# A change to a kernel

A Trainium2 kernel in raw Bass. Each change is traced through the code before it is run; then its result is given, and at the end why.

## The inputs

The reference program's inputs, by name, type and shape:

~~~text
x: float32 [16, 512, 256]
ctx_1024: float32 [16, 1601, 256]
mask_BxS2_bk0: bool [16, 1601]
L0_xattn_Wq: float32 [256, 256]
L0_xattn_Wkv: float32 [256, 512]
L0_xattn_Wp: float32 [256, 256]
L0_xattn_bp: float32 [256]
L0_xattn_ln_g: float32 [16]
L0_xattn_ln_b: float32 [16]
L0_ffn_U1: float32 [256, 64]
L0_ffn_V1: float32 [64, 1024]
L0_ffn_b1: float32 [1024]
L0_ffn_U2: float32 [1024, 64]
L0_ffn_V2: float32 [64, 256]
L0_ffn_b2: float32 [256]
L1_xattn_Wq: float32 [256, 16]
L1_xattn_bq: float32 [16]
L1_xattn_Wk: float32 [256, 16]
L1_xattn_bk: float32 [16]
L1_xattn_Wv: float32 [256, 16]
L1_xattn_bv: float32 [16]
L1_xattn_Wout: float32 [256, 256]
L1_xattn_bout: float32 [256]
L1_ffn_phi: float32 [256, 64, 32]
L1_ffn_W: float32 [64, 256, 256]
L1_ffn_b: float32 [64, 256]
~~~

## The kernel

This version passes the check below. Parts that the changes do not touch are left out, as marked.

~~~python
from contextlib import ExitStack
import concourse.bass as bass
from concourse import mybir
ALU = mybir.AluOpType
ACT = mybir.ActivationFunctionType
AX = mybir.AxisListType
F32 = mybir.dt.float32
BF16 = mybir.dt.bfloat16
I32 = mybir.dt.int32
P = 128
B, S, D = 16, 512, 256
NK = 1601
QT = S // P
KC = -(-NK // P)
KL = NK - (KC - 1) * P
H, HD = 16, 16
HG = 4
G = H // HG
NP = 6 * HD
NR = NP + 3
# ... lines 21 to 23 left out
A1 = 16
NS, SP_, NE = 2048, 32, 64
# ... lines 26 to 30 left out
STEPS = G * KC
GELU_C = 0.7978845608028654
GELU_A = 0.044715
def key_rows(c):
    return P if c < KC - 1 else KL
# ... lines 36 to 46 left out
    at = []
# ... lines 48 to 50 left out
    for i, label in enumerate(HEAD_BANK):
        head[label] = i * HEAD_PACE
    head["X", 4, 0] += 2.0
    for label, pos in head.items():
# ... lines 55 to 63 left out
    for label, pos in head.items():
# ... lines 65 to 144 left out
    for pos, _, of, label in sorted(at):
# ... lines 146 to 149 left out
SIGNALS = {
    "T": ("h_full", "h_free"), "K": ("h_full", "h_free"), "Q": ("h_full", "h_free"), "kv1": ("h_full", "h_free"),
    "X": ("h_full", "h_free", "pl_ready"), "ssq": ("ssq_done",), "kn": ("kn_ready",),
    "ln0v": ("ln0_var",), "ln0a": ("xn0_ready",),
    "attnT": ("t_mm", "t_act"), "proj": ("t_mm",), "v2": ("t_mm",), "xT": ("t_mm", "t_act"), "u1": ("t_mm", "t_act"),
    "V1": ("t_mm", "t_act"), "gpre": ("g_pre",), "gtanh": ("g_tanh",), "gpost": ("g_post",), "U2": ("t_mm",),
# ... lines 156 to 162 stand in the diff
    name = label[0]
    if name == "ld":
        return [(f"cin_loaded{label[1] % 2}", 16)]
# ... lines 166 to 174 left out
    value, at = {}, {}
    for it in range(-2, B + 1):
# ... lines 177 to 196 left out
def at(name, b, *label):
    return AT[(name, b) + label]
# ... lines 199 to 208 left out
def ring_uses():
# ... lines 210 to 221 left out
    last = {2: None, 3: None, 7: None}
    ring, homes, back = {}, [], {}
# ... lines 224 to 232 left out
        last[home] = i
        ring[use] = i
    return ring, homes, [(u, k) for u, k in order]
RING, HOMES, RING_ORDER = ring_uses()
def lent_until(b):
    return max(i for i, (_, k) in enumerate(RING_ORDER) if HOMES[i][0] == 7 and k < STEPS * (b + 1) + 38)
def layers(nc, x, ctx_in, mask, w, x3_d, xn_d, xnT_d, y_d, out):
    with ExitStack() as keep:
# ... lines 241 to 257 stand in the diff
        bank = [psum[:, i, :] for i in range(8)]
        S_BANK, V_BANK, H_BANK, T_BANK = (0, 1), 4, 5, (6, 7)
        k_d = nc.dram_tensor("k_planes", (B, 2, P, 3, NK), BF16, kind="Internal").ap()
# ... lines 261 to 263 left out
        wq = sb("wq", [P, 2, D])
        wkv = sb("wkv", [P, 2, 2 * D])
# ... lines 266 to 273 left out
        bq = sb("bq", [A1, 1])
        bkv = sb("bkv", [P, 1])
        sel = sb("sel", [P, P])
        wst = sb("wst", [P, D + 1])
# ... lines 278 to 280 left out
        gcol = sb("gcol", [P, 1])
        bcol = sb("bcol", [P, 1])
        mean_w = sb("mean_w", [P, 4, H])
        maskb = sb("maskb", [P, KC, B])
        cin = sb("cin", [P, 2, 4, D])
        cT = sb("cT", [P, 2, 2, S])
        kraw = sb("kraw", [P, 2, 4, D])
        sq = sb("sq", [P, 4, D])
        ssq = sb("ssq", [P, 4, H])
# ... lines 290 to 294 left out
        xk = sb("xk", [P, 2, S])
# ... lines 296 to 305 stand in the diff
        nr = sb("nr", [HG * QT, P])
        o_sb = sb("o_sb", [P, S])
        rec = sb("rec", [P, QT * HG])
        attn = sb("attn", [P, QT, D])
        xw = sb("xw", [P, QT, D])
        xn = sb("xn", [P, QT, D])
        xnT = sb("xnT", [P, 2, S])
        bst = sb("bst", [P, QT, 6])
        mv = sb("mv", [P, QT, 2])
        rs = sb("rs", [P, QT])
        pT = sb("pT", [P, S])
        hx = sb("hx", [P, 4, S])
        g_a = sb("g_a", [P, S])
        gt = sb("gt", [P, S])
        kv1T = sb("kv1T", [P, NK])
        kva = sb("kva", [P, KC, 3 * A1])
# ... lines 322 to 324 left out
        qa = sb("qa", [P, QT, P])
        ksum = sb("ksum", [P, 4, 4])
        onec = sb("onec", [A1, 1])
        qvar = sb("qvar", [P, QT])
        sg = sb("sg", [P, QT])
        powers = sb("powers", [P, 3])
        rs3 = sb("rs3", [P, QT])
# ... lines 332 to 337 stand in the diff
        setup_pool = sem("setup_pool")
        setup_pe = sem("setup_pe")
# ... lines 340 to 342 left out
        h_full = sem("h_full")
        h_free = sem("h_free")
        ssq_done = sem("ssq_done")
        kn_ready = sem("kn_ready")
        pl_ready = sem("pl_ready")
# ... lines 348 to 357 left out
        s_full = sem("s_full")
        s_exp = sem("s_exp")
        pv_mm = sem("pv_mm")
# ... lines 361 to 364 left out
        based = sem("based")
        t_mm = sem("t_mm")
        t_act = sem("t_act")
# ... lines 368 to 373 stand in the diff
        g_post = sem("g_post")
# ... lines 375 to 377 left out
        sc_inv = sem("sc_inv")
# ... lines 379 to 384 stand in the diff
                if 0 <= b < B and label[0] in steps:
                    steps[label[0]](b, *label[1:])
        def alone(it, steps):
            for s in range(STEPS):
                for place in range(3):
                    woven_steps(it, steps, s, place)
        block = st.enter_context(nc.Block())
# ... lines 392 to 399 stand in the diff
                (u2[:, :, :], w["L0_ffn_U2"].rearrange("(k p) n -> p k n", p=P)),
# ... lines 401 to 410 left out
            ]
# ... lines 412 to 426 stand in the diff
                prev = {0: (b - 1, 4, 0), 1: (b - 1, 3, 1), 2: (b, 0, 1), 3: (b, 1, 1), 4: (b, 2, 1)}[n]
                if prev[0] >= 0:
                    sp.wait_ge(h_full, at("h_full", prev[0], "T", *prev[1:]))
                if n == 1:
                    sp.dma_start(cin[:, i, :, :], x[b].rearrange("(t p) d -> p t d", p=P)).then_inc(cin_loaded[i], 16)
                elif n == 4:
                    sp.dma_start(cin[0:KL, i, 0, :], ctx_d[b, (KC - 1) * P:NK, :]).then_inc(cin_loaded[i], 16)
# ... lines 434 to 482 left out
            def load_tail(b):
# ... lines 484 to 489 left out
                for r in (0, 64):
                    sp.dma_start(kv1T[r:r + 32, 0:3 * S].rearrange("a (x n) -> a x n", n=P),
                                 kv1_d[b, 0:3].rearrange("i (j a) n -> a (i j) n", j=4)).then_inc(kv1_loaded, 16)
                    sp.dma_start(kv1T[r:r + 32, 3 * S:NK], kv1_d[b, 3][0:32, 0:NK - 3 * S]).then_inc(kv1_loaded, 16)
            def store_tail(b):
                sp.wait_ge(t_dve, at("t_dve", b, "res", 3, QT - 1))
                sp.dma_start(x3_d[b].rearrange("(p t) d -> p t d", t=QT), xw[:, :, :]).then_inc(x_stored, 16)
                sp.wait_ge(xn_ready, at("xn_ready", b, "lna", 3))
                sp.dma_start(xn_d[b].rearrange("(p t) d -> p t d", t=QT), xn[:, :, :]).then_inc(x_stored, 16)
                sp.wait_ge(t_act, at("t_act", b, "xT", 3, 1))
                sp.dma_start(xnT_d[b], xnT[:, :, :]).then_inc(x_stored, 16)
            def load_maxima(n):
                sp.wait_ge(nm_ready, n + 1)
# ... lines 503 to 513 stand in the diff
                for s in range(STEPS):
                    n, c = b * G + s // KC, s % KC
                    if c == MAX_STEP + 1 and n + 1 < B * G:
# ... lines 517 to 524 stand in the diff
            pool.wait_ge(ident_made, 1)
# ... lines 526 to 539 stand in the diff
                ins.then_inc(pool_step, 1)
                pool.wait_ge(pool_step, count[0])
            def first_norm(b):
                pool.wait_ge(ln0_var, at("ln0_var", b, "ln0v"))
                link(pool.tensor_scalar(rs0[:, :], mv0[:, :, 1], EPS, None, ALU.add))
                link(pool.tensor_tensor(rs0[:, :], rs0[:, :], powers[:, 0:1].broadcast_to((P, QT)), ALU.pow))
                for t in range(QT):
                    ins = pool.tensor_scalar(cin[:, 1, t, :], cin[:, 1, t, :], mv0[:, t, 0:1], rs0[:, t:t + 1],
                                             ALU.subtract, ALU.mult)
                ins.then_inc(xn0_ready, 1)
            def scaled(b, n):
# ... lines 551 to 558 left out
                src = kraw[:, n % 2, 0:m, :].rearrange("p c (h d) -> p c h d", h=H)
# ... lines 560 to 569 left out
            def base(b, k):
                if k == 1:
                    pool.wait_ge(xw_loaded, at("xw_loaded", b, "ldX"))
                else:
                    pool.wait_ge(xn_ready, at("xn_ready", b, "lna", k - 1))
                bias = (bpr, b2r, bor)[k - 1]
                pool.tensor_tensor(xw[:, :, :], xw[:, :, :], bias[:, None, :].broadcast_to((P, QT, D)),
                                   ALU.add).then_inc(based, 1)
            def normalised(b, k):
                pool.wait_ge(ln_var, at("ln_var", b, "lnv", k))
# ... lines 580 to 591 stand in the diff
                    pool.wait_ge(h_free, at("h_free", b, "V1", f))
                n = at("g_pre", b, "gpre", f)
                if n >= 3:
                    pool.wait_ge(g_post, n - 2)
                t, h = gts[f % 2][:, :], hx[:, f % 4, :]
                link(pool.tensor_tensor(t, h, h, ALU.mult))
# ... lines 598 to 603 stand in the diff
                pool.tensor_tensor(h, h, t, ALU.add).then_inc(g_post, 1)
            def keys_centred(b):
                pool.wait_ge(kv1_loaded, at("kv1_loaded", b, "ldX"))
                pool.wait_ge(km_ready, at("km_ready", b, "kmr"))
                pool.tensor_scalar(kv1T[:, :], kv1T[:, :], kmean[:, 0:1], None, ALU.subtract).then_inc(kc_ready, 1)
            def score_inverse(b):
                pool.wait_ge(sc_var, at("sc_var", b, "cse"))
                link(pool.tensor_tensor(sg[:, :], qvar[:, :], powers[:, 1:2].broadcast_to((P, QT)), ALU.pow))
                link(pool.tensor_scalar(sg[:, :], sg[:, :], 1e-8, None, ALU.add))
# ... lines 613 to 642 stand in the diff
                    pe.wait_ge(cin_loaded[i], at(f"cin_loaded{i}", b, "ld", n))
# ... lines 644 to 646 left out
                else:
                    for h in range(2):
                        last = tr(hb[:, h * KL:(h + 1) * KL], cin[0:KL, i, 0, h * P:(h + 1) * P], ident[0:KL, 0:KL])
                last.then_inc(h_full, 1)
# ... lines 651 to 662 stand in the diff
                                  start=(k == 0), stop=(k == 1))
# ... lines 664 to 670 stand in the diff
                        last = mm(hb[32 * j:32 * j + 32, 0:w], w1kv[:, k, :], cT[:, n % 2, k, j * P:j * P + w],
# ... lines 672 to 678 stand in the diff
                        last = tr(hb[:, a * P:(a + 1) * P], kraw[:, n % 2, a, h * P:(h + 1) * P], ident[:, :])
# ... lines 680 to 682 left out
                last.then_inc(h_full, 1)
# ... lines 684 to 795 left out
            def keys_mean(b):
# ... lines 797 to 807 left out
            def covariance(b):
# ... lines 809 to 853 left out
            def layer_one_out(b, t):
                if t == 0:
                    pe.wait_ge(t_act, at("t_act", b, "o1"))
                if t >= 2:
                    pe.wait_ge(t_dve, at("t_dve", b, "res", 3, t - 2))
                mm((b6, b7)[t % 2][:, 0:D + 1], pT[:, t * P:(t + 1) * P], wst[:, :], start=True,
                   stop=True).then_inc(t_mm, 1)
            steps = {"T": transpose_in, "K": keys_values, "Q": queries, "kv1": layer_one_keys, "X": transpose_heads,
                     "attnT": heads_transposed, "proj": project, "xT": transpose_x, "u1": ffn_rank, "V1": ffn_up,
# ... lines 863 to 875 stand in the diff
                    n = b * G + g
                    pieces = iter(pieces_of(b * STEPS + s))
# ... lines 878 to 903 left out
            alone(B, steps)
        @block.scalar
        def _(act):
# ... lines 907 to 916 stand in the diff
                    fn(cT[:, 0, :, 0:KL], hb[:, 0:2 * KL].rearrange("p (h k) -> p h k", h=2),
                       ACT.Copy).then_inc(h_free, 1)
# ... lines 919 to 922 left out
            def keys_values(b, c):
# ... lines 924 to 929 stand in the diff
                fn(kraw[0:m, n % 2, a, :], hb[0:m, 0:D], ACT.Copy)
                if a == 0:
                    squares_free(b, n)
# ... lines 933 to 938 stand in the diff
                fn(sq[:, 2 * i:2 * i + 2, :].rearrange("p a d -> p (a d)"), hb, ACT.Square).then_inc(h_free, 1)
# ... lines 940 to 946 stand in the diff
                   accum_out=ksum[0:r, b % 4, i:i + 1]).then_inc(h_free, 1)
            def transposed_heads(b, n, h):
# ... lines 949 to 954 stand in the diff
                fn(xk[:, i, 0:m], hb[:, 0:m], ACT.Identity, bias=bcol[:, 0:1], scale=gcol[:, 0:1])
                fn(pl[:, i, 0, 0:m], hb[:, 0:m], ACT.Identity, bias=bcol[:, 0:1], scale=gcol[:, 0:1]).then_inc(h_free, 1)
            def exponentials(b, g, c, j):
                m, k = key_rows(c), STEPS * b + KC * g + c
                act.wait_ge(s_full, 4 * k + j + 1)
                if j == 0 and k >= 2:
                    act.wait_ge(pv_mm, k - 1)
                fn(probs[0:m, 4 * (k % 2) + j, :], bank[S_BANK[j % 2]][0:m, :], ACT.Exp,
                   scale=float(HD) ** 0.5).then_inc(s_exp, 1)
# ... lines 964 to 976 left out
            def ffn_up(b, f):
                if f < 4:
                    act.wait_ge(t_mm, at("t_mm", b, "V1", f))
                    src, signal = b6, t_act
                else:
                    act.wait_ge(h_full, at("h_full", b, "V1", f))
                    src, signal = hb, h_free
# ... lines 984 to 993 left out
            def layer_one_exp(b, p):
# ... lines 995 to 997 left out
                act.wait_ge(h_full, at("h_full", b, "s1", p))
                fn(hx[0:m, c % 4, :], hb[0:m, :], ACT.Exp, bias=maskb[0:m, c, b:b + 1]).then_inc(h_free, 1)
                if c + 1 < KC:
                    act.wait_ge(t_mm, at("t_mm", b, "s1", p))
                    fn(hx[:, c % 4 + 1, :], b6, ACT.Exp, bias=maskb[:, c + 1, b:b + 1]).then_inc(t_act, 1)
            def layer_one_copied(b):
                act.wait_ge(t_mm, at("t_mm", b, "pv1", 3))
                fn(pT[:, :], b7, ACT.Copy).then_inc(t_act, 1)
            steps = {"T": transposed_in, "K": keys_values, "Q": queries, "kv1": layer_one_keys, "X": transposed_heads,
                     "attnT": lambda b, h: to_xnT(b, h, "attnT", h), "xT": lambda b, k, h: to_xnT(b, h, "xT", k, h),
# ... lines 1008 to 1013 stand in the diff
                    n = b * G + g
# ... lines 1015 to 1026 left out
        def _(dve):
            v = nc.vector
            hb = bank[H_BANK]
            b6, b7 = bank[T_BANK[0]], bank[T_BANK[1]]
            made = [0]
            def setup(ins):
                made[0] += 1
                ins.then_inc(setup_dve, 1)
# ... lines 1035 to 1083 stand in the diff
                ins.then_inc(dve_step, 1)
                dve.wait_ge(dve_step, count[0])
            def first_moments(b):
                dve.wait_ge(cin_loaded[1], at("cin_loaded1", b, "ld", 1))
                for t in range(QT):
                    ins = v.bn_stats(bst0[:, t, :], cin[:, 1, t, :])
                link(ins)
                for t in range(QT):
                    ins = v.bn_aggr(mv0[:, t, :], bst0[:, t, :])
                ins.then_inc(ln0_var, 1)
            def square_sums(b, n):
# ... lines 1095 to 1113 left out
            def maxima_rows(n):
                r = RING["max", n]
                src = bank[HOMES[r][0]][0:HG * QT, 0:P]
# ... lines 1117 to 1136 left out
            def residual(b, k, i):
# ... lines 1138 to 1142 left out
                else:
                    src = (b6, b7)[i % 2]
                    link(v.reciprocal(rs3[:, i:i + 1], src[:, D:D + 1]))
                    v.scalar_tensor_tensor(out=xw[:, i, :], in0=src[:, 0:D], scalar=rs3[:, i:i + 1], in1=xw[:, i, :],
                                           op0=ALU.mult, op1=ALU.add).then_inc(t_dve, 1)
            def row_sums(b, k, t):
                dve.wait_ge(t_dve, at("t_dve", b, "res", k, t if k == 3 else t // 2))
                v.bn_stats(bst[:, t, :], xw[:, t, :]).then_inc(ln_sum, 1)
            def moments(b, k):
                dve.wait_ge(ln_sum, at("ln_sum", b, "bns", k, QT - 1))
# ... lines 1153 to 1158 stand in the diff
                v.tensor_scalar(kmean[:, :], kmean[:, :], 1.0 / NK, None, ALU.mult).then_inc(km_ready, 1)
            def covariance(b):
                dve.wait_ge(t_mm, at("t_mm", b, "cov"))
                v.tensor_scalar(cov[:, :], b6[0:A1, 0:A1], 1.0 / (NK - 1), None, ALU.mult).then_inc(t_dve, 1)
            def covariance_queries(b):
                dve.wait_ge(t_mm, at("t_mm", b, "cq"))
                v.tensor_tensor(cq, b6[0:A1, :], q1T[:, :], ALU.mult).then_inc(t_dve, 1)
# ... lines 1166 to 1168 left out
            def scale_queries(b):
                dve.wait_ge(sc_inv, at("sc_inv", b, "sgp"))
                for r in (0, 64):
                    ins = v.tensor_tensor(qa[:, :, r:r + A1], b6[:, A1:(QT + 1) * A1].rearrange("p (t d) -> p t d", d=A1),
                                          sg[:, :, None].broadcast_to((P, QT, A1)), ALU.mult)
                ins.then_inc(t_dve, 1)
# ... lines 1175 to 1177 left out
            def layer_one_values(b):
                dve.wait_ge(t_mm, at("t_mm", b, "v1"))
# ... lines 1180 to 1188 stand in the diff
            maxima_rows(0)
            for k in range(-AHEAD, 0):
                for p in pieces_of(k):
                    row_piece(*p)
            for b in range(B):
                for s in range(STEPS):
# ... lines 1195 to 1212 left out
                    woven_steps(b, steps, s, 2)
                    piece()
# ... lines 1215 to 1222 stand in the diff
    RING = 10
    AHEAD = RING - QT
# ... lines 1225 to 1229 left out
    lg_d = nc.dram_tensor("logit_scratch", (PAIRS, QT, P, NSL, 2 * SL), F32, kind="Internal").ap()
    with ExitStack() as st:
# ... lines 1232 to 1239 stand in the diff
        xnb = sb("xnb", [P, 2, QT, D])
        slT = sb("slT", [P, 2, 2, 2, SL])
# ... lines 1242 to 1257 left out
        x3 = [xnb[:, i, :, :] for i in range(2)] + [
            flat[:, 3 * YB + i * QT * D:3 * YB + (i + 1) * QT * D].rearrange("p (t d) -> p t d", d=D) for i in range(2)]
# ... lines 1260 to 1266 stand in the diff
        negs_made = sem("negs_made")
        l_mm = sem("l_mm")
# ... lines 1269 to 1292 left out
        o_ready = sem("o_ready")
        o_stored = [sem(f"o_stored{i}") for i in range(4)]
# ... lines 1295 to 1304 stand in the diff
                sp.dma_start(we[:, s % 2, :, :, :], w["L1_ffn_W"][s * EN:(s + 1) * EN].rearrange(
                    "n (k p) e -> p n k e", p=P)).then_inc(par_in[s % 2], 16)
# ... lines 1307 to 1319 left out
            def residual(b):
# ... lines 1321 to 1365 left out
        def _(pool):
            def normalise(n):
                d = disp[:, n % RING, :, :]
                pool.wait_ge(summed, n + 1)
                pool.tensor_tensor(d, d, rz[:, n % 2, None, :].broadcast_to((P, B, SL)),
                                   ALU.mult).then_inc(normed, 1)
            for n in range(TILES):
                normalise(n)
# ... lines 1374 to 1381 stand in the diff
                if u >= 4:
# ... lines 1383 to 1540 left out
        def _(dve):
            v = nc.vector
            v.memset(negs[:, :, :], -3.0e38).then_inc(negs_made, 1)
            def front(n):
                dve.wait_ge(l_copied, 4 * n + 4)
                d = disp[:, n % RING, :, :]
                base = 5 * n
# ... lines 1548 to 1563 left out
            def back(n):
                dve.wait_ge(exped, n + 1)
                d = disp[:, n % RING, :, :]
                base = 4 * n
# ... lines 1568 to 1637 left out
def kernel(**inputs):
# ... lines 1639 to 1651 left out
    x3_d = nc.dram_tensor("x3_scratch", (B, S, D), F32, kind="Internal").ap()
    xn_d = nc.dram_tensor("xn_scratch", (B, S, D), F32, kind="Internal").ap()
    xnT_d = nc.dram_tensor("xnT_scratch", (B, P, 2, S), F32, kind="Internal").ap()
    y_d = nc.dram_tensor("y_scratch", (B, NS, D), F32, kind="Internal").ap()
# ... lines 1656 to 1658 left out
~~~

## The check

Each version is built for the chip and then run in the instruction-level simulator with its race detector on. The run must end, and the outputs must be finite and agree with the reference within bounds. A version can fail by a data race, a semaphore race, a deadlock, NaN or inf, wrong values, a read of memory that it has not written, or a refusal by the build. The simulator fills memory that was never written with NaN and refuses most reads of bytes that still belong to an earlier tile.

## Change 1, to the kernel above

~~~diff
--- before.py
+++ after.py
@@ -156,7 +156,10 @@
     "pT2": ("t_act",), "q1": ("t_mm", "t_act"), "kc": ("kc_ready",), "km": ("t_mm",), "kmr": ("km_ready",), "cov": ("t_mm",), "cove": ("t_dve",), "cq": ("t_mm",),
     "cqe": ("t_dve",), "cs": ("t_mm",), "cse": ("sc_var",), "sgp": ("sc_inv",), "qs": ("t_dve",), "qaT": ("t_mm",), "q1a": ("t_dve",), "v1": ("t_mm",), "v1e": ("t_dve",),
     "pv1": ("t_mm",), "o1": ("t_act",), "out": ("t_mm",), "res": ("t_dve",), "bns": ("ln_sum",), "lnv": ("ln_var",),
-    "lna": ("xn_ready",), "base": ("based",)}
+    "lna": ("ln_root", "xn_ready"), "base": ("based",)}
+HEAD_ONLY = ("T", "K", "Q", "kv1", "X")
+def head_home(b, *label):
+    return 6 if b == 0 and label[0] in HEAD_ONLY and at("h_full", b, *label) % 2 == 0 else 5
 def plane_buffer(b, at, label):
     return (at[("pl_ready", b) + ("X",) + label[1:]] - 1) % 2
 def landed(b, label, at):
@@ -241,17 +244,22 @@
         sbk = lambda name, shape, dt=F32: keep.enter_context(nc.sbuf_tensor(name, shape, dt))
         ident = sbk("ident", [P, P])
         psum = keep.enter_context(nc.psum_tensor("psum", [P, 8, 512], F32))
-        stage_one(nc, x, ctx_in, mask, w, x3_d, xn_d, xnT_d, ident, psum)
-        stage_two(nc, w, x3_d, xn_d, xnT_d, y_d, out, ident, psum)
-NLOAD = 24 + 2 * (P // HD) + 4 + 1
+        xT = sbk("xT", [P, B, 2, S])
+        phi = sbk("phi", [P, 2, NS])
+        stage_one(nc, x, ctx_in, mask, w, x3_d, xn_d, xnT_d, ident, psum, xT, phi)
+        stage_two(nc, w, x3_d, xn_d, xnT_d, y_d, out, ident, psum, xT, phi)
+NLOAD = 22 + 4 + 1
 def planes_stored(b, i):
     return max(v for k, v in AT.items() if k[0] == f"pl_stored{i}" and k[1] <= b)
 def planes_before(use):
     return PLANES[use - 2]
 PLANES = {AT[("pl_ready", k[1], "X") + k[3:]] - 1: v for k, v in AT.items() if k[0].startswith("pl_stored")}
+SETUP_HEAD = 30
 SETUP_DVE = 51
+POOL_HEAD = 4
 SETUP_POOL = 8
-def stage_one(nc, x, ctx_d, mask, w, x3_d, xn_d, xnT_d, ident, psum):
+MASK_IN = SETUP_HEAD + 5
+def stage_one(nc, x, ctx_d, mask, w, x3_d, xn_d, xnT_d, ident, psum, xT, phi):
     with ExitStack() as st:
         sb = lambda name, shape, dt=F32: st.enter_context(nc.sbuf_tensor(name, shape, dt))
         sem = lambda name: st.enter_context(nc.semaphore(name))
@@ -296,10 +304,13 @@
         pl = sb("pl", [P, 2, 3, S], BF16)
         vst = sb("vst", [P, G, 4, HG, HV])
         kv1s = sb("kv1s", [P, P])
-        kst = [sb(f"kst{g}", [P, HG, NK], BF16) for g in range(G)]
-        qst = [sb(f"qst{g}", [P, HG, S], BF16) for g in range(G)]
+        stacks = xT[:, :, :, :].rearrange("p b k s -> p (b k s)").bitcast(BF16)
+        KN, QN = HG * NK, HG * S
+        kst = [stacks[:, g * KN:(g + 1) * KN].rearrange("p (j n) -> p j n", j=HG) for g in range(G)]
+        qst = [stacks[:, G * KN + g * QN:G * KN + (g + 1) * QN].rearrange("p (j n) -> p j n", j=HG)
+               for g in range(G - 1)] + [sb("qst3", [P, HG, S], BF16)]
         vaug = sb("vaug", [P, 2, KC, GV])
-        probs = sb("probs", [P, 8, S])
+        probs = phi[:, :, :].rearrange("p k n -> p (k n)").rearrange("p (a s) -> p a s", a=8)
         mx = sb("mx", [P, 2, HG * QT, 4])
         nmx = sb("nmx", [P, HG * QT])
         nT = sb("nT", [HG * QT, 3, P], BF16)
@@ -332,6 +343,8 @@
         q1a = g_a[:, :]
         cq = gt[0:A1, :]
         gts = [g_a, gt]
+        first_in = sem("first_in")
+        cols_in = sem("cols_in")
         weights_in = sem("weights_in")
         ident_made = sem("ident_made")
         setup_dve = sem("setup_dve")
@@ -368,6 +381,7 @@
         t_dve = sem("t_dve")
         ln_sum = sem("ln_sum")
         ln_var = sem("ln_var")
+        ln_root = sem("ln_root")
         xn_ready = sem("xn_ready")
         g_pre = sem("g_pre")
         g_tanh = sem("g_tanh")
@@ -379,6 +393,7 @@
         pool_step = sem("pool_step")
         dve_step = sem("dve_step")
         x_stored = sem("x_stored")
+        early_in = sem("early_in")
         def woven_steps(it, steps, s, place):
             for of, label in WOVEN[s][place]:
                 b = it + of
@@ -392,8 +407,6 @@
         @block.sync
         def _(sp):
             loads = [
-                (wq[:, :, :], w["L0_xattn_Wq"].rearrange("(k p) n -> p k n", p=P)),
-                (wkv[:, :, :], w["L0_xattn_Wkv"].rearrange("(k p) n -> p k n", p=P)),
                 (wp[:, :, :], w["L0_xattn_Wp"].rearrange("(k p) n -> p k n", p=P)),
                 (u1[:, :, :], w["L0_ffn_U1"].rearrange("(k p) n -> p k n", p=P)),
                 (v1[:, :], w["L0_ffn_V1"]),
@@ -412,15 +425,10 @@
             for j in range(4):
                 loads.append((bkv[32 * j:32 * j + A1, :], w["L1_xattn_bk"].rearrange("(p a) -> p a", a=1)))
                 loads.append((bkv[32 * j + A1:32 * j + 32, :], w["L1_xattn_bv"].rearrange("(p a) -> p a", a=1)))
-            for j in range(P // HD):
-                loads.append((gcol[HD * j:HD * j + HD, :], w["L0_xattn_ln_g"].rearrange("(p a) -> p a", a=1)))
-                loads.append((bcol[HD * j:HD * j + HD, :], w["L0_xattn_ln_b"].rearrange("(p a) -> p a", a=1)))
             for j in range(4):
                 loads.append((probs[32 * j:32 * j + A1, :, :].rearrange("p a b -> p (a b)").rearrange(
                     "p (h n) -> p h n", h=H), w["L1_xattn_Wout"].rearrange("(h p) n -> p h n", p=A1)))
-            loads.append((kraw[0:B, :, :, :].rearrange("p a b c -> p (a b c)").bitcast(I32)[:, 0:NK], mask))
-            for dst, src in loads:
-                sp.dma_start(dst, src, allow_slow_non_contiguous=True).then_inc(weights_in, 16)
+            loads.append((hx[0:B, :, :].rearrange("p a b -> p (a b)").bitcast(I32)[:, 0:NK], mask))
             assert len(loads) == NLOAD
             def load_block(b, n):
                 i = n % 2
@@ -503,11 +511,26 @@
                 for r in range(3):
                     sp.dma_start(qst[n % G][96 + r:97 + r, :, :].rearrange("o j (t q) -> o (j t) q", q=P),
                                  nT[:, r, :]).then_inc(nm_loaded, 16)
+            def second_stage_loads():
+                sp.wait_ge(s_full, 4 * STEPS * B)
+                sp.wait_ge(pv_mm, KC * B * G)
+                sp.wait_ge(x_stored, at("x_stored", B - 2, "st3"))
+                sp.dma_start(phi[:, :, :], w["L1_ffn_phi"].rearrange("(k p) n q -> p k (n q)", p=P)).then_inc(early_in, 16)
+                for b0 in range(0, B, 4):
+                    b1 = min(b0 + 4, B - 1)
+                    sp.dma_start(xT[:, b0:b1, :, :], xnT_d[b0:b1].rearrange("b p k s -> p b k s")).then_inc(early_in, 16)
             steps = {"ld": load_block, "stV": store_values, "stkv1": store_keys_one, "stX": store_planes,
                      "ldS": load_stacks, "ldV": load_values, "ldX": load_tail, "st3": store_tail}
-            sp.wait_ge(setup_dve, SETUP_DVE + 1)
-            sp.wait_ge(setup_pool, SETUP_POOL)
+            sp.dma_start(wq[:, :, :], w["L0_xattn_Wq"].rearrange("(k p) n -> p k n", p=P)).then_inc(first_in, 16)
+            sp.dma_start(wkv[:, :, :], w["L0_xattn_Wkv"].rearrange("(k p) n -> p k n", p=P)).then_inc(first_in, 16)
             alone(-2, steps)
+            for j in range(P // HD):
+                sp.dma_start(gcol[HD * j:HD * j + HD, :], w["L0_xattn_ln_g"].rearrange("(p a) -> p a", a=1),
+                             allow_slow_non_contiguous=True).then_inc(cols_in, 16)
+                sp.dma_start(bcol[HD * j:HD * j + HD, :], w["L0_xattn_ln_b"].rearrange("(p a) -> p a", a=1),
+                             allow_slow_non_contiguous=True).then_inc(cols_in, 16)
+            for dst, src in loads:
+                sp.dma_start(dst, src, allow_slow_non_contiguous=True).then_inc(weights_in, 16)
             alone(-1, steps)
             load_maxima(0)
             for b in range(B):
@@ -517,8 +540,13 @@
                         load_maxima(n + 1)
                     for place in range(3):
                         woven_steps(b, steps, s, place)
-            alone(B, steps)
+            for s in range(STEPS):
+                for place in range(3):
+                    woven_steps(B, steps, s, place)
+                if s == 0:
+                    second_stage_loads()
             sp.wait_ge(x_stored, at("x_stored", B - 1, "st3"))
+            sp.wait_ge(early_in, 16 * 5)
         @block.gpsimd
         def _(pool):
             pool.memset(ident[:, :], 0.0).then_inc(ident_made, 1)
@@ -526,14 +554,11 @@
             pool.affine_select(out=ident[:, :], in_=ident[:, :], compare_op=ALU.not_equal, fill=1.0,
                                base=0, pattern=[[-1, P]], channel_multiplier=1).then_inc(ident_made, 1)
             pool.wait_ge(ident_made, 2)
-            for g in range(G):
-                pool.memset(kst[g][96:NR, :, :], 1.0).then_inc(setup_pool, 1)
-                pool.wait_ge(setup_pool, g + 1)
             pool.memset(vst[:, :, :, :, :], 1.0).then_inc(setup_pool, 1)
             for i, e in enumerate((-0.5, 0.5, -1.0)):
                 pool.memset(powers[:, i:i + 1], e).then_inc(setup_pool, 1)
-            pool.wait_ge(setup_pool, SETUP_POOL)
-            pool.wait_ge(setup_dve, SETUP_DVE + 1)
+            pool.wait_ge(setup_pool, POOL_HEAD)
+            pool.wait_ge(setup_dve, SETUP_HEAD)
             count = [0]
             def link(ins):
                 count[0] += 1
@@ -580,12 +605,17 @@
                 if k == 1 and b >= 1:
                     pool.wait_ge(x_stored, at("x_stored", b - 1, "st3"))
                 link(pool.tensor_scalar(rs[:, :], mv[:, :, 1], EPS, None, ALU.add))
-                link(pool.tensor_tensor(rs[:, :], rs[:, :], powers[:, 0:1].broadcast_to((P, QT)), ALU.pow))
+                pool.tensor_tensor(rs[:, :], rs[:, :], powers[:, 0:1].broadcast_to((P, QT)), ALU.pow).then_inc(ln_root, 1)
+                pool.wait_ge(ln_root, at("ln_root", b, "lna", k))
+                if b == B - 1:
+                    return
                 for t in range(QT):
                     ins = pool.tensor_scalar(xn[:, t, :], xw[:, t, :], mv[:, t, 0:1], rs[:, t:t + 1],
                                              ALU.subtract, ALU.mult)
                 ins.then_inc(xn_ready, 1)
             def gelu_inside(b, f):
+                if b == B - 1:
+                    return
                 if f < 4:
                     pool.wait_ge(t_act, at("t_act", b, "V1", f))
                 else:
@@ -598,6 +628,8 @@
                 link(pool.tensor_scalar(t, t, GELU_A, 1.0, ALU.mult, ALU.add))
                 pool.tensor_tensor(t, t, h, ALU.mult).then_inc(g_pre, 1)
             def gelu_outside(b, f):
+                if b == B - 1:
+                    return
                 pool.wait_ge(g_tanh, at("g_tanh", b, "gtanh", f))
                 t, h = gts[f % 2][:, :], hx[:, f % 4, :]
                 link(pool.tensor_tensor(t, t, h, ALU.mult))
@@ -613,30 +645,32 @@
                 pool.tensor_tensor(sg[:, :], sg[:, :], powers[:, 2:3].broadcast_to((P, QT)), ALU.pow).then_inc(sc_inv, 1)
             steps = {"ln0a": first_norm, "kn": scaled, "X": planes, "base": base, "lna": normalised,
                      "gpre": gelu_inside, "gpost": gelu_outside, "kc": keys_centred, "sgp": score_inverse}
-            for it in range(-1, B + 1):
+            alone(-1, steps)
+            pool.wait_ge(pl_ready, at("pl_ready", 0, "X", 4, 0))
+            for g in range(G):
+                pool.memset(kst[g][96:NR, :, :], 1.0).then_inc(setup_pool, 1)
+                pool.wait_ge(setup_pool, POOL_HEAD + g + 1)
+            pool.wait_ge(setup_dve, SETUP_DVE + 1)
+            for it in range(B + 1):
                 alone(it, steps)
         @block.tensor
         def _(pe):
             mm = nc.tensor.matmul
             tr = nc.tensor.transpose
             pe.wait_ge(ident_made, 2)
-            pe.wait_ge(setup_dve, SETUP_DVE)
-            pe.wait_ge(setup_pool, SETUP_POOL)
-            mf = hx[:, :, :].rearrange("p a b -> p (a b)")
-            for c in range(KC):
-                m = key_rows(c)
-                last = tr(bank[0][0:m, B * c:B * c + B], mf[0:B, c * P:c * P + m], ident[0:B, 0:B])
-            last.then_inc(setup_pe, 1)
-            pe.wait_ge(setup_dve, SETUP_DVE + 1)
+            pe.wait_ge(setup_dve, SETUP_HEAD)
+            pe.wait_ge(setup_pool, POOL_HEAD)
             hb = bank[H_BANK]
             b6, b7 = bank[T_BANK[0]], bank[T_BANK[1]]
             def head_bank(b, *label):
                 n = at("h_full", b, *label)
-                if n >= 2:
-                    pe.wait_ge(h_free, n - 1)
+                back = 2 if b == 0 and label[0] in HEAD_ONLY else 1
+                if n > back:
+                    pe.wait_ge(h_free, n - back)
+                return bank[head_home(b, *label)]
             def transpose_in(b, n, h):
                 i = n % 2
-                head_bank(b, "T", n, h)
+                hb = head_bank(b, "T", n, h)
                 if n == 1:
                     pe.wait_ge(xn0_ready, at("xn0_ready", b, "ln0a"))
                 else:
@@ -651,12 +685,14 @@
             def keys_values(b, c):
                 n, m = block_of(c), key_rows(c)
                 a = c - chunks_of(n)[0]
-                head_bank(b, "K", c)
+                hb = head_bank(b, "K", c)
+                pe.wait_ge(h_free, at("h_free", b, "T", n, int(n < 4)))
                 for k in range(2):
                     last = mm(hb[0:m, :], cT[:, n % 2, k, a * P:a * P + m], wkv[:, k, :], start=(k == 0), stop=(k == 1))
                 last.then_inc(h_full, 1)
             def queries(b, i):
-                head_bank(b, "Q", i)
+                hb = head_bank(b, "Q", i)
+                pe.wait_ge(h_free, at("h_free", b, "T", 1, 1))
                 for a in range(2):
                     for k in range(2):
                         last = mm(hb[:, a * D:(a + 1) * D], cT[:, 1, k, (2 * i + a) * P:(2 * i + a + 1) * P], wq[:, k, :],
@@ -664,7 +700,10 @@
                 last.then_inc(h_full, 1)
             def layer_one_keys(b, i):
                 n, m = (0, 2, 3, 4)[i], min(S, NK - i * S)
-                head_bank(b, "kv1", i)
+                if b == 0 and i == 0:
+                    pe.wait_ge(weights_in, 16 * NLOAD)
+                hb = head_bank(b, "kv1", i)
+                pe.wait_ge(h_free, at("h_free", b, "T", n, int(n < 4)))
                 for k in range(2):
                     for j in range(-(-m // P)):
                         w = min(P, m - j * P)
@@ -672,7 +711,7 @@
                                   start=(k == 0), stop=(k == 1), skip_group_check=True)
                 last.then_inc(h_full, 1)
             def transpose_heads(b, n, h):
-                head_bank(b, "X", n, h)
+                hb = head_bank(b, "X", n, h)
                 pe.wait_ge(kn_ready, at("kn_ready", b, "kn", n))
                 if n < 4:
                     for a in range(4):
@@ -863,13 +902,23 @@
                      "U2": ffn_down, "v2": ffn_out, "q1": layer_one_queries, "km": keys_mean, "v1": layer_one_tokens,
                      "cov": covariance, "cq": covariance_queries, "cs": score_variances, "qaT": scaled_queries, "s1": layer_one_scores,
                      "pv1": layer_one_weigh, "out": layer_one_out}
+            def mask_columns():
+                pe.wait_ge(setup_dve, MASK_IN)
+                mf = hx[:, :, :].rearrange("p a b -> p (a b)")
+                for c in range(KC):
+                    m = key_rows(c)
+                    last = tr(bank[0][0:m, B * c:B * c + B], mf[0:B, c * P:c * P + m], ident[0:B, 0:B])
+                last.then_inc(setup_pe, 1)
             alone(-1, steps)
+            mask_columns()
             for u in range(64):
                 row_piece(0, u)
             maxima(0)
             for k in range(-AHEAD, 0):
                 for p in pieces_of(k):
                     row_piece(*p)
+            pe.wait_ge(setup_pool, SETUP_POOL)
+            pe.wait_ge(setup_dve, SETUP_DVE + 1)
             for b in range(B):
                 for s in range(STEPS):
                     g, c = s // KC, s % KC
@@ -907,10 +956,11 @@
             fn = nc.scalar.activation
             hb = bank[H_BANK]
             b6, b7 = bank[T_BANK[0]], bank[T_BANK[1]]
-            act.wait_ge(setup_dve, SETUP_DVE + 1)
-            act.wait_ge(setup_pool, SETUP_POOL)
+            act.wait_ge(setup_dve, SETUP_HEAD)
+            act.wait_ge(setup_pool, POOL_HEAD)
             def transposed_in(b, n, h):
                 act.wait_ge(h_full, at("h_full", b, "T", n, h))
+                hb = bank[head_home(b, "T", n, h)]
                 if n < 4:
                     fn(cT[:, n % 2, h, :], hb, ACT.Copy).then_inc(h_free, 1)
                 else:
@@ -924,6 +974,7 @@
                 n, m = block_of(c), key_rows(c)
                 a, i = c - chunks_of(n)[0], (0, 2, 3, 4).index(n)
                 act.wait_ge(h_full, at("h_full", b, "K", c))
+                hb = bank[head_home(b, "K", c)]
                 if a == 0 and (b, i) != (0, 0):
                     act.wait_ge(v_stored, at("v_stored", b, "stV", i) - 16)
                 fn(vst[0:m, :, a, :, 0:HD], hb[0:m, D:2 * D].rearrange("p (g j d) -> p g j d", g=G, j=HG), ACT.Copy)
@@ -933,6 +984,7 @@
                 fn(sq[0:m, a, :], hb[0:m, 0:D], ACT.Square).then_inc(h_free, 1)
             def queries(b, i):
                 act.wait_ge(h_full, at("h_full", b, "Q", i))
+                hb = bank[head_home(b, "Q", i)]
                 fn(kraw[:, 1, 2 * i:2 * i + 2, :].rearrange("p a d -> p (a d)"), hb, ACT.Copy)
                 if i == 0:
                     squares_free(b, 1)
@@ -940,7 +992,10 @@
             def layer_one_keys(b, i):
                 m = min(S, NK - i * S)
                 act.wait_ge(h_full, at("h_full", b, "kv1", i))
-                if (b, i) != (0, 0):
+                hb = bank[head_home(b, "kv1", i)]
+                if (b, i) == (0, 0):
+                    act.wait_ge(weights_in, 16 * NLOAD)
+                else:
                     act.wait_ge(kv1_stored, at("kv1_stored", b, "stkv1", i) - 16)
                 r, w = (P, P) if m == S else (32, m)
                 fn(kv1s[0:r, 0:w], hb[0:r, 0:w], ACT.Identity, bias=bkv[0:r, 0:1],
@@ -949,6 +1004,7 @@
                 done = at("pl_ready", b, "X", n, h)
                 i, m = (done - 1) % 2, S if n < 4 else 2 * KL
                 act.wait_ge(h_full, at("h_full", b, "X", n, h))
+                hb = bank[head_home(b, "X", n, h)]
                 if done >= 3:
                     act.wait_ge(pl_ready, done - 2)
                     act.wait_ge(pl_stored[i], planes_before(done - 1))
@@ -1008,6 +1064,7 @@
                      "u1": ffn_rank, "V1": ffn_up, "gtanh": gelu_tanh, "pT2": ffn_rank_out, "q1": layer_one_queries,
                      "s1": layer_one_exp, "o1": layer_one_copied}
             alone(-1, steps)
+            act.wait_ge(setup_dve, SETUP_DVE + 1)
             for b in range(B):
                 for s in range(STEPS):
                     g, c = s // KC, s % KC
@@ -1035,49 +1092,54 @@
                 dve.wait_ge(setup_dve, made[0])
             for i in range(8):
                 setup(v.memset(bank[i], 0.0))
-            setup(v.memset(onec[:, :], 1.0))
-            setup(v.memset(kv1T[:, :], 0.0))
-            setup(v.memset(g_a[:, :], 0.0))
-            setup(v.memset(qa[:, :, :], 0.0))
+            setup(v.memset(kraw[:, :, :, :], 0.0))
+            setup(v.memset(mean_w[:, :, :], 0.0))
             setup(v.memset(ksum[:, :, :], 0.0))
-            setup(v.memset(sel[:, :], 0.0))
-            setup(v.memset(kva[:, :, :], 0.0))
-            setup(v.memset(kva[:, :, 2 * A1:2 * A1 + 1], 1.0))
-            setup(v.memset(wst[:, :], 0.0))
-            setup(v.memset(maskb[:, :, :], 0.0))
-            setup(v.memset(mean_w[:, :, :], 0.0))
-            dve.wait_ge(weights_in, 16 * NLOAD)
-            mf = hx[:, :, :].rearrange("p a b -> p (a b)")
-            setup(v.tensor_copy(mf[0:B, 0:NK], kraw[0:B, :, :, :].rearrange("p a b c -> p (a b c)").bitcast(I32)[:, 0:NK]))
+            dve.wait_ge(first_in, 32)
             for k in range(2):
                 for n, wt in ((k, wq[:, k, :]), (2 + k, wkv[:, k, 0:D])):
                     wh = wt.rearrange("p (h d) -> p h d", h=H)
                     setup(v.tensor_reduce(mean_w[:, n, :], wh, AX.X, ALU.add))
                     setup(v.tensor_scalar(mean_w[:, n, :], mean_w[:, n, :], 1.0 / HD, None, ALU.mult))
                     setup(v.tensor_tensor(wh, wh, mean_w[:, n, :, None].broadcast_to((P, H, HD)), ALU.subtract))
-            for j in range(4):
-                setup(v.tensor_reduce(wst[32 * j:32 * j + A1, 0:D],
-                                      probs[32 * j:32 * j + A1, :, :].rearrange("p a b -> p (a b)").rearrange(
-                                          "p (h n) -> p n h", h=H), AX.X, ALU.add))
-            dve.wait_ge(ident_made, 2)
-            for j in range(4):
-                setup(v.tensor_copy(wst[32 * j:32 * j + 32, D:D + 1],
-                                    ident[32 * j:32 * j + 32, 32 * j + A1:32 * j + A1 + 1]))
-            for j in range(4):
-                for r in (0, 64):
-                    setup(v.tensor_copy(sel[32 * j:32 * j + A1, r:r + A1],
-                                        ident[32 * j:32 * j + A1, 32 * j:32 * j + A1]))
-            setup(v.tensor_scalar(bq[:, :], bq[:, :], 1.0 / A1, None, ALU.mult))
+            setup(v.memset(onec[:, :], 1.0))
+            setup(v.memset(g_a[:, :], 0.0))
+            setup(v.memset(qa[:, :, :], 0.0))
+            setup(v.memset(sel[:, :], 0.0))
+            setup(v.memset(wst[:, :], 0.0))
+            setup(v.memset(maskb[:, :, :], 0.0))
+            dve.wait_ge(cols_in, 16 * 2 * (P // HD))
             setup(v.tensor_scalar(gcol[:, :], gcol[:, :], float(HD) ** 0.5, None, ALU.mult))
-            setup(v.memset(kraw[:, :, :, :], 0.0))
-            assert made[0] == SETUP_DVE, made
-            dve.wait_ge(setup_pe, 1)
-            v.tensor_scalar(maskb[:, 0:KC - 1, :], bank[0][:, 0:(KC - 1) * B].rearrange("p (c b) -> p c b", b=B),
-                            -1e-32, None, ALU.mult)
-            v.tensor_scalar(maskb[0:KL, KC - 1, :], bank[0][0:KL, (KC - 1) * B:KC * B],
-                            -1e-32, None, ALU.mult).then_inc(setup_dve, 1)
-            dve.wait_ge(setup_dve, SETUP_DVE + 1)
-            dve.wait_ge(setup_pool, SETUP_POOL)
+            assert made[0] == SETUP_HEAD, made
+            def setup_rest():
+                setup(v.memset(kv1T[:, :], 0.0))
+                setup(v.memset(kva[:, :, :], 0.0))
+                setup(v.memset(kva[:, :, 2 * A1:2 * A1 + 1], 1.0))
+                dve.wait_ge(weights_in, 16 * NLOAD)
+                mf = hx[:, :, :].rearrange("p a b -> p (a b)")
+                setup(v.tensor_scalar(bq[:, :], bq[:, :], 1.0 / A1, None, ALU.mult))
+                setup(v.tensor_copy(mf[0:B, 0:NK], mf[0:B, 0:NK].bitcast(I32)))
+                assert made[0] == MASK_IN, made
+                for j in range(4):
+                    setup(v.tensor_reduce(wst[32 * j:32 * j + A1, 0:D],
+                                          probs[32 * j:32 * j + A1, :, :].rearrange("p a b -> p (a b)").rearrange(
+                                              "p (h n) -> p n h", h=H), AX.X, ALU.add))
+                dve.wait_ge(ident_made, 2)
+                for j in range(4):
+                    setup(v.tensor_copy(wst[32 * j:32 * j + 32, D:D + 1],
+                                        ident[32 * j:32 * j + 32, 32 * j + A1:32 * j + A1 + 1]))
+                for j in range(4):
+                    for r in (0, 64):
+                        setup(v.tensor_copy(sel[32 * j:32 * j + A1, r:r + A1],
+                                            ident[32 * j:32 * j + A1, 32 * j:32 * j + A1]))
+                assert made[0] == SETUP_DVE, made
+                dve.wait_ge(setup_pe, 1)
+                v.tensor_scalar(maskb[:, 0:KC - 1, :], bank[0][:, 0:(KC - 1) * B].rearrange("p (c b) -> p c b", b=B),
+                                -1e-32, None, ALU.mult)
+                v.tensor_scalar(maskb[0:KL, KC - 1, :], bank[0][0:KL, (KC - 1) * B:KC * B],
+                                -1e-32, None, ALU.mult).then_inc(setup_dve, 1)
+                dve.wait_ge(setup_dve, SETUP_DVE + 1)
+            dve.wait_ge(setup_pool, POOL_HEAD)
             count = [0]
             def link(ins):
                 count[0] += 1
@@ -1153,6 +1215,34 @@
                 for t in range(QT):
                     ins = v.bn_aggr(mv[:, t, :], bst[:, t, :])
                 ins.then_inc(ln_var, 1)
+            def normalised(b, k):
+                if b < B - 1:
+                    return
+                dve.wait_ge(ln_root, at("ln_root", b, "lna", k))
+                for t in range(QT):
+                    ins = v.tensor_scalar(xn[:, t, :], xw[:, t, :], mv[:, t, 0:1], rs[:, t:t + 1], ALU.subtract, ALU.mult)
+                ins.then_inc(xn_ready, 1)
+            def gelu_inside(b, f):
+                if b < B - 1:
+                    return
+                if f < 4:
+                    dve.wait_ge(t_act, at("t_act", b, "V1", f))
+                else:
+                    dve.wait_ge(h_free, at("h_free", b, "V1", f))
+                n = at("g_pre", b, "gpre", f)
+                if n >= 3:
+                    dve.wait_ge(g_post, n - 2)
+                t, h = gts[f % 2][:, :], hx[:, f % 4, :]
+                link(v.tensor_tensor(t, h, h, ALU.mult))
+                link(v.tensor_scalar(t, t, GELU_A, 1.0, ALU.mult, ALU.add))
+                v.tensor_tensor(t, t, h, ALU.mult).then_inc(g_pre, 1)
+            def gelu_outside(b, f):
+                if b < B - 1:
+                    return
+                dve.wait_ge(g_tanh, at("g_tanh", b, "gtanh", f))
+                t, h = gts[f % 2][:, :], hx[:, f % 4, :]
+                link(v.tensor_tensor(t, t, h, ALU.mult))
+                v.tensor_tensor(h, h, t, ALU.add).then_inc(g_post, 1)
             def keys_mean(b):
                 dve.wait_ge(t_mm, at("t_mm", b, "km"))
                 link(v.tensor_reduce(kmean[:, :], b6[:, 0:4], AX.X, ALU.add))
@@ -1180,9 +1270,10 @@
                 bv = b6[:, 0:32 * KC].rearrange("p (c n) -> p c n", n=32)
                 v.tensor_copy(kva[:, 0:KC - 1, 0:2 * A1], bv[:, 0:KC - 1, :])
                 v.tensor_copy(kva[0:KL, KC - 1, 0:2 * A1], bv[0:KL, KC - 1, :]).then_inc(t_dve, 1)
-            steps = {"ln0v": first_moments, "ssq": square_sums, "res": residual, "bns": row_sums, "lnv": moments, "kmr": keys_mean, "cove": covariance,
+            steps = {"lna": normalised, "gpre": gelu_inside, "gpost": gelu_outside, "ln0v": first_moments, "ssq": square_sums, "res": residual, "bns": row_sums, "lnv": moments, "kmr": keys_mean, "cove": covariance,
                      "cqe": covariance_queries, "cse": score_variances, "qs": scale_queries, "q1a": scaled_queries, "v1e": layer_one_values}
             alone(-1, steps)
+            setup_rest()
             for u in range(64):
                 row_piece(0, u)
             minus_maximum(0)
@@ -1215,8 +1306,7 @@
                     piece()
             heads_out(B * G - 1)
             alone(B, steps)
-def stage_two(nc, w, x3_d, xn_d, xnT_d, y_d, out, ident, psum):
-    phi_d = w["L1_ffn_phi"].rearrange("(k p) n q -> p k (n q)", p=P)
+def stage_two(nc, w, x3_d, xn_d, xnT_d, y_d, out, ident, psum, xT, phi):
     SL = P
     NSL = NS // SL
     EN = SL // SP_
@@ -1232,8 +1322,6 @@
         sb = lambda name, shape, dt=F32: st.enter_context(nc.sbuf_tensor(name, shape, dt))
         sem = lambda name: st.enter_context(nc.semaphore(name))
         bank = [psum[:, i, :] for i in range(8)]
-        xT = sb("xT", [P, B, 2, S])
-        phi = sb("phi", [P, 2, NS])
         disp = sb("disp", [P, RING, B, SL])
         we = sb("we", [P, 2, EN, 2, D])
         be = sb("be", [P, 2, D])
@@ -1260,7 +1348,6 @@
         exT = [flat[:, 4 * YB + i * S:4 * YB + (i + 1) * S] for i in range(4)]
         rc = sb("rc", [P, 4, QT])
         x_in = sem("x_in2")
-        phi_in = sem("phi_in")
         par_in = [sem(f"par_in{i}") for i in range(2)]
         xn_in = [sem(f"xn_in{i}") for i in range(2)]
         made = sem("made2")
@@ -1295,10 +1382,7 @@
         block = st.enter_context(nc.Block())
         @block.sync
         def _(sp):
-            sp.dma_start(phi[:, :, :], phi_d).then_inc(phi_in, 16)
-            for b4 in range(4):
-                sp.dma_start(xT[:, 4 * b4:4 * b4 + 4, :, :],
-                             xnT_d[4 * b4:4 * b4 + 4].rearrange("b p k s -> p b k s")).then_inc(x_in, 16)
+            sp.dma_start(xT[:, B - 1, :, :], xnT_d[B - 1]).then_inc(x_in, 16)
             def parameters(s):
                 if s >= 2:
                     sp.wait_ge(y_ready, PAIRS * (s - 1))
@@ -1374,8 +1458,7 @@
         @block.tensor
         def _(pe):
             mm = nc.tensor.matmul
-            pe.wait_ge(phi_in, 16)
-            pe.wait_ge(x_in, 64)
+            pe.wait_ge(x_in, 16)
             def logits(n, q):
                 u = 4 * n + q
                 s, t = n // QT, n % QT
~~~

### Trace

1. Hunks in order.
- SIGNALS: "lna" also counts `ln_root`; `HEAD_ONLY` and `head_home` choose bank 5 or 6.
- `layers`: `xT` and `phi` become kept buffers. `NLOAD`, `SETUP_HEAD`, `POOL_HEAD`, `MASK_IN` change or appear.
- Buffers: `kst` and `qst[0..2]` alias `xT` as BF16; `probs` aliases `phi`; `qst3` stands alone.
- Semaphores `first_in`, `cols_in`, `ln_root`, `early_in` are added.
- SP: start waits are gone, wq/wkv go first, gcol/bcol and the weights after `alone(-2)`, the mask goes to `hx`, and `second_stage_loads` is added.
- Pool: the kst memsets move after `alone(-1)`; batch B-1 skips normalise and gelu.
- PE: `head_bank` goes two deep for batch 0, K/Q/kv1 gain waits, and `mask_columns` moves.
- ACT: shorter start waits and the chosen head bank.
- DVE: setup is split and takes batch B-1's lna/gpre/gpost.
- Stage two: only `xT[:, B-1]` is loaded.

2. Setup counts. DVE head: 8 banks, then kraw, mean_w, ksum = 11; 2*2*3 = 12 gives 23; six memsets 29; gcol 30 = `SETUP_HEAD`. `setup_rest`: kv1T, kva, kva = 33, bq 34, mask copy 35 = `MASK_IN`; 4 wst reductions 39, 4 copies 43, 8 sel copies 51 = `SETUP_DVE`. All three asserts hold. Pool: vst plus three powers = 4, plus G = 4 memsets = 8. Loads: 45 less 2 and less 16 = 27 = 22+4+1. `cols_in`: 8*2 DMAs reach 256, matching `16 * 2 * (P // HD)`.

3. Alias sizes. xT has 16*2*512 = 16384 fp32 = 32768 bf16. KN = 4*1601 = 6404, four make 25616; QN = 2048, three make 6144; the end is 31760, inside. Starts are element aligned. probs needs 8*512 = 4096 fp32, phi has 2*2048 = 4096. Stage one goes from 51232+16384+16384 = 84000 bytes to 65536+16384+4096 = 86016, growth 2016 bytes. The full total cannot be formed because many allocations are left out. Stage two keeps the same sum.

4. Can the start deadlock? SP issues wq and wkv, then `alone(-2)`, and only then the gcol/bcol loads, while PE waits for `SETUP_HEAD`, which waits for `cols_in`. A `load_block(0, 2)` inside `alone(-2)` would wait on `h_full` for T(0,0,1), which PE could not yet produce. Blocks 0 and 1 of batch 0 have `prev[0] = -1` and do not wait. Block 2 reuses cin slot 0, so its natural place is after T(0,0,1) in iteration -1. The placement lines are left out; no printed line puts it in -2.

5. Who supplies data for head work of batch 0? wq/wkv: DVE waits `first_in` 32 and centres them before 30. gcol and bcol are both covered by `cols_in`. vst ones and powers are covered by `POOL_HEAD`. w1kv: PE waits `weights_in` for kv1 (0,0); bkv: ACT waits the same value. ksum, kraw and mean_w are in the head. All 27 weight DMAs are issued before `alone(-1)`, so these waits can be met.

6. Two head banks. For b = 0, use 1 is in bank 5, 2 in bank 6, 3 in bank 5 with `h_free >= 1`, a middle use 20 in bank 6 with `h_free >= 18`: the same-bank predecessor is freed. The first head use of batch 1 waits `n-1`, so everything in bank 6 has been read. PE writes one bank while ACT reads the other, so there is no collision in one bank. Every printed ACT head function picks `head_home`. V1 is outside `HEAD_ONLY`, hence bank 5 and depth 1.

7. What did depth one imply? K, Q and kv1 read cT, which ACT writes while freeing T; formerly `n-1` covered it. Now `pe.wait_ge(h_free, at("h_free", b, "T", n, int(n < 4)))` does; for n = 4 it names h = 0, the single block. Q waits for T(1,1). X waits for `kn_ready`. The reverse direction, ACT overwriting cT, waits for `h_full` of a later PE use; the Trainium skill says MATMULs complete in program order (TensorE: Matmul & The Clock Gate), so earlier readers are done.

8. Mask. SP loads int32 into hx[0:16, 0:1601]; hx holds 2048 per partition. DVE converts in place after `weights_in`, element for element at the same address. PE waits for 35, transposes into bank 0 and signals `setup_pe`; DVE reads bank 0 afterwards. PE continues with `row_piece(0, u)` without waiting for that read. Would a row piece write bank 0? `last = {2: None, 3: None, 7: None}` lists homes 2, 3 and 7, so no. Score banks 0 and 1 follow only after `pe.wait_ge(setup_dve, SETUP_DVE + 1)`. ACT has the same wait before overwriting hx or probs, which held the mask and Wout.

9. Late memsets. kst rows 96:99 are filled after Pool's own X(4,0) planes, and PE waits `setup_pool` 8 before the main loop. Pieces before that need the 96 plane rows; their body is left out. SP loads rows below 96, so the memset overlaps no such load. kv1T is zeroed in `setup_rest`; could SP's first tail load beat it? `load_maxima(0)` waits `nm_ready`, which DVE gives only after `setup_rest`, and it precedes the batch loop. This closes.

10. Early second-stage loads. They follow step 0 of `alone(B)`. `s_full >= 4*52*16` = 3328 covers every score matmul reading kst/qst; `pv_mm >= 13*16*4` = 832 covers every probs reader, one per step as `act.wait_ge(pv_mm, k - 1)` shows. Row pieces precede their scores on PE. Stack and maxima DMAs were consumed by those matmuls. `x_stored` of batch 14 covers xnT_d[0:15]. Is its store already issued? Every label of batch 15 must run by iteration 16, so offsets are at least -1 and batch 14's store ran by iteration 15. No cycle follows: PE's main loop does not need SP work of iteration 16. Ranges are 0:4, 4:8, 8:12, 12:15; with phi five DMAs, 80, and `early_in` is awaited at 80 before the block ends.

11. Stage two. `xT[:, 15]` starts at bf16 element 30720 and overlaps old qst2, but is written in the next block, after SP waited for the last `x_stored`. PE waits `x_in` 16. phi and xT[0:15] have landed. `phi_in` disappears together with its printed wait.

12. Last batch split. Pool writes rs and increments `ln_root` for every (b, k), including 15. DVE waits that, reads mv and rs, writes xn and raises `xn_ready`; Pool's base waits for it. xn's store of batch 14 is covered by Pool's `x_stored` wait before `ln_root`. This also orders Pool's last `xn_ready` before DVE's first. For k+1, Pool rewrites rs only after `ln_var`, which DVE raises after reading rs.

13. Gelu on DVE. f = 0 waits V1's signal and `g_post >= n-2`; buffers alternate g_a, gt. f = 1 waits for Pool's last post of batch 14, which used gt. ACT's tanh of batch 14 had consumed Pool's last `g_pre` before its V1 of batch 15, and PE's U2 its last `g_post`, so mixed increments are ordered. `link` completes each dependent DVE pair, as the Trainium skill asks for same-engine reads after writes (VectorE: DVE Perf Modes). All engines walk the same WOVEN order in `alone(B)`, so gpre waits only on an earlier V1 and an earlier gpost, and gpost only on an earlier gtanh; no cycle.

14. Weighing. No printed line yields a certain fault. The riskiest access is the early DMA into xT and phi over the stacks and probs, closed by `sp.wait_ge(s_full, 4 * STEPS * B)` and `sp.wait_ge(pv_mm, KC * B * G)`. The residue is the unseen placement of "ld" in iteration -2, which would deadlock, then the 2016 bytes and unseen users of the aliased buffers. The forecast is a pass.

Verdict before the run: it passes the check (chance of passing: 79 in 100).

### Result

The version passed the check. It also gave the right result on a Trainium2 chip.

## Why change 1 passed

A near version failed with a data race:

~~~text
RaceCondition: Serialization hazard (Pool instruction with Q7 core 6 writing SBUF partitions 96-111 then Pool instruction with Q7 core 0 writing SBUF partitions 96-111): the earlier instruction is Pool instruction #109 and engine Pool is only synchronized with Pool instructions through #108 when the current instruction issues; two Q7 cores both reading, or both writing, the same 16 SBUF partitions at the same time can corrupt data and hang the Pool engine (seen on trn2 hardware). Make the Pool engine wait for the earlier instruction's completion before it issues the current one.
Earlier instruction:
[cut]
~~~

From that version to this one:

~~~diff
--- before.py
+++ after.py
@@ -647,4 +647,5 @@
                      "gpre": gelu_inside, "gpost": gelu_outside, "kc": keys_centred, "sgp": score_inverse}
             alone(-1, steps)
+            pool.wait_ge(pl_ready, at("pl_ready", 0, "X", 4, 0))
             for g in range(G):
                 pool.memset(kst[g][96:NR, :, :], 1.0).then_inc(setup_pool, 1)
~~~

The easiest place to break is Pool's moved block. Head planes for batch 0 now run in `alone(-1, steps)`, directly before `pool.memset(kst[g][96:NR, :, :], 1.0)`. That memset starts at partition 96, so Q7 core 0 serves partitions 96-111. An earlier Pool instruction starting at partition 0 serves them with core 6. The buffers need not overlap: the message flags two cores on the same 16 partitions.

The line `pool.wait_ge(pl_ready, at("pl_ready", 0, "X", 4, 0))` makes Pool wait for its own plane work first. The near version lacks only that line. Its message says core 6 of instruction #109 meets core 0 while Pool is synchronized only through #108. The cut message does not name the lines; #109 is likely the last plane write.

The later memsets are ordered by `pool.wait_ge(setup_pool, POOL_HEAD + g + 1)`. In the kernel before the change the memsets followed `pool.wait_ge(ident_made, 2)`, and no plane work preceded them.

The deciding rule comes from the message. The Trainium skill (GPSIMD Engine Reference) supports its base, that consecutive Pool instructions are no barrier between cores, but warns only of stale reads.

The trace in hindsight. The forecast was right. The pass rested mainly on steps 6, 7 and 10 to 13, but the near version's hazard was never tested. Step 9 notes that the memsets come after "Pool's own X(4,0) planes" and checks data overlap only, not the Q7 core split or the wait on `pl_ready`. Step 14 names another access as the riskiest. The counts 30, 35, 51, 27, 256, 31760, 2016, 3328, 832 and 80 hold. Step 4 left the placement of "ld" open, and steps 9 and 10 leaned on left-out bodies; the pass settles that the build fits and that no deadlock occurs.

To carry over. When a Pool instruction starting at a nonzero partition is moved behind other Pool work, check that Pool waits for the preceding instruction's completion, even if the two touch different buffers, because the start partition changes which Q7 core serves each group of 16.
